# A change to a kernel

A Trainium2 kernel in Tile for eight cores. Each change is traced through the code before it is run; then its result is given, and at the end why.

## The inputs

From the reference program:

~~~python
kernel_name = 'mk_flamingo_gated_d1_seqx_r4_59f3fa'
~~~

The reference program's inputs, by name, type and shape, before any split over the cores:

~~~text
x: bfloat16 [4, 512, 512]
ctx_512: bfloat16 [4, 512, 128]
g_xattn: bfloat16 [1]
g_ffn: bfloat16 [1]
L0_xattn_W_k: bfloat16 [128, 128]
L0_xattn_b_k: bfloat16 [128]
L0_xattn_ln_gamma: bfloat16 [512]
L0_xattn_ln_beta: bfloat16 [512]
L0_ffn_gate_w: bfloat16 [512, 32]
L0_ffn_e_bias: bfloat16 [32]
L0_ffn_Wu: bfloat16 [32, 512, 256]
L0_ffn_Wd: bfloat16 [32, 256, 512]
L0_ffn_Wsu: bfloat16 [512, 1024]
L0_ffn_Wsd: bfloat16 [1024, 512]
~~~

## The kernel

This version passes the check below.

~~~python
from contextlib import ExitStack
import concourse.bass as bass
import concourse.tile as tile
from concourse import mybir
from concourse.libnrt import PhysicalAddress, get_dma_mask_from_physical, logical_to_physical_core_id
BF = mybir.dt.bfloat16
F32 = mybir.dt.float32
I32 = mybir.dt.int32
ALU = mybir.AluOpType
ACT = mybir.ActivationFunctionType
AX = mybir.AxisListType
ENG = mybir.EngineType
NT = 2
NE = 32
ME = 16
C = 32
DEPTH = 4
CAP = 32
MORE = -(-128 // CAP) - 1
PIECES = [(0, 0, 256), (0, 256, 512), (1, 0, 256), (1, 256, 512)]
TURNS = 32
W0, W1, W2 = 6, 2, 10
ISQ = 512 ** -0.5
def input_shard_spec():
    return {
        "x": (("core_a", "core_b"), "hbm", None),
        "ctx_512": (("core_a", "core_b"), None, None),
        "L0_ffn_Wu": ("hbm", None, None),
        "L0_ffn_Wd": ("hbm", None, None),
    }
def kernel(tc, ins, outs):
    nc = tc.nc
    V, S, G, T = nc.vector, nc.scalar, nc.gpsimd, nc.tensor
    x, ctx = ins["x"], ins["ctx_512"]
    out = outs[0]
    with (
        tc.sbuf_pool(name="sb", bufs=1) as sb,
        tc.psum_pool(name="ps", bufs=1) as ps,
        ExitStack() as es,
    ):
        def pt_(tag, shape, dt=F32, bufs=1):
            return ps.tile(shape, dt, name="p_" + tag, tag=tag, bufs=bufs)
        def mm(shape, dt=F32):
            return pt_("mm", shape, dt, 3)
        def hb_(shape, dt=F32):
            return pt_("up", shape, dt, 1)
        rhb = sb.tile([128, NT, 512], BF, name="rhb")
        rpk = sb.tile([128, 2, NT, ME], BF, name="rpk")
        rpt = sb.tile([128, NT, 512], BF, name="rpt")
        every = [sb.tile([128, 8, b - a], BF, name="every%d" % k) for k, (t, a, b) in enumerate(PIECES)]
        cc = es.enter_context(tc.collective(replica_groups=[list(range(8))],
                                            shared_outs=[rhb[:], rpk[:], rpt[:]] + [e[:] for e in every],
                                            sems=4 + 2 * len(PIECES)))
        def to_partner(dst, src, sem):
            for arm in tc.SwitchCoreId([ENG.Pool], n=256):
                d = logical_to_physical_core_id(arm.logical ^ 1, arm.node_id_4)
                pa = PhysicalAddress.from_phys(d)
                s = src(arm.logical % 2) if callable(src) else src
                cc.remote_dma(dst, s, remote_sem=cc.sems[sem], pid=pa.pnc, routing_id=pa.rid,
                              dma_engine_mask=get_dma_mask_from_physical(arm.pa.phys, d))
        xs = sb.tile([128, NT, 512], BF, name="xs")
        wk = sb.tile([128, 128], BF, name="wk")
        cx = sb.tile([128, 4, 128], BF, name="cx")
        gam = sb.tile([128, 512], BF, name="gam")
        bet = sb.tile([128, 512], BF, name="bet")
        ebi = sb.tile([128, NE], BF, name="ebi")
        gx = sb.tile([128, 2], BF, name="gx")
        gate = sb.tile([128, 4, NE], BF, name="gate")
        wsu = sb.tile([128, 4, 1024], BF, name="wsu")
        wsd = sb.tile([128, 8, 512], BF, name="wsd")
        wu = sb.tile([128, ME, 4, 256], BF, name="wu")
        wd = sb.tile([128, ME, 2, 512], BF, name="wd")
        nc.sync.dma_start(out=cx[:], in_=ctx[0].rearrange("(p c) d -> p c d", c=4))
        nc.scalar.dma_start(out=wk[:], in_=ins["L0_xattn_W_k"][:, :])
        nc.sync.dma_start(out=xs[:], in_=x[0].rearrange("(p t) d -> p t d", t=NT))
        nc.sync.dma_start(out=gam[:], in_=ins["L0_xattn_ln_gamma"][:].partition_broadcast(128))
        nc.sync.dma_start(out=gate[:], in_=ins["L0_ffn_gate_w"].rearrange("(c p) e -> p c e", p=128))
        nc.sync.dma_start(out=gx[:, 0:1], in_=ins["g_xattn"][:].partition_broadcast(128))
        nc.sync.dma_start(out=bet[:], in_=ins["L0_xattn_ln_beta"][:].partition_broadcast(128))
        nc.sync.dma_start(out=gx[:, 1:2], in_=ins["g_ffn"][:].partition_broadcast(128))
        nc.sync.dma_start(out=ebi[:], in_=ins["L0_ffn_e_bias"][:].partition_broadcast(128))
        wq = []
        def wload(o, i):
            d = nc.sync.dma_start(out=o, in_=i)
            if len(wq) >= DEPTH:
                tc.add_manual_dep(d.ins, wq[-DEPTH].ins.name,
                                  mybir.DependencyInfo(mybir.DependencyClass.Sync, mybir.DependencyReason.SCHED_ONLY),
                                  reason="bounded queue")
            wq.append(d)
        def load_quad(q):
            for e in range(4 * q, 4 * q + 4):
                wload(wu[:, e], ins["L0_ffn_Wu"][e].rearrange("(c p) i -> p c i", p=128))
            for e in range(4 * q, 4 * q + 4):
                wload(wd[:, e], ins["L0_ffn_Wd"][e].rearrange("(c p) h -> p c h", p=128))
        for c in range(4):
            wload(wsu[:, c], ins["L0_ffn_Wsu"][c * 128:(c + 1) * 128])
        load_quad(0)
        for c in range(4):
            wload(wsd[:, 2 * c:2 * c + 2], ins["L0_ffn_Wsd"][c * 256:(c + 1) * 256].rearrange("(c p) e -> p c e", p=128))
        for q in range(1, ME // 4):
            load_quad(q)
        es.enter_context(tc.manual_schedule(engines={ENG.PE, ENG.Activation, ENG.DVE}))
        warm = sb.tile([128, 1], F32, name="warm")
        mh = sb.tile([128, 1], F32, name="mh")
        onb = sb.tile([128, 512], BF, name="onb")
        ones = sb.tile([128, 128], F32, name="ones")
        idf = sb.tile([128, 128], F32, name="idf")
        idb = sb.tile([128, 128], BF, name="idb")
        tri = sb.tile([128, 128], BF, name="tri")
        iot = sb.tile([128, C, ME], BF, name="iot")
        gsp = sb.tile([128, NT, 8], F32, name="gsp")
        g8 = sb.tile([128, NT, 8], F32, name="g8")
        t8 = sb.tile([128, NT, 8], F32, name="t8")
        V.memset(onb[:], 1.0)
        V.memset(warm[:], 0.0)
        V.memset(mh[:], -0.5)
        V.memset(ones[:], 1.0)
        V.memset(gsp[:], -1.0e30)
        half = V.partition_id() % 2
        own_e, own_h = bass.ds(half * ME, ME), bass.ds(half, 1)
        G.affine_select(out=idb[:], in_=onb[:, 0:128], pattern=[[-1, 128]], base=0, channel_multiplier=1,
                        compare_op=ALU.is_equal, fill=0.0)
        G.affine_select(out=idf[:], in_=ones[:], pattern=[[-1, 128]], base=0, channel_multiplier=1,
                        compare_op=ALU.is_equal, fill=0.0)
        G.affine_select(out=tri[:], in_=onb[:, 0:128], pattern=[[1, 128]], base=0, channel_multiplier=-1,
                        compare_op=ALU.is_gt, fill=0.0)
        G.iota(iot[:], pattern=[[1, C], [0, ME]], base=1, channel_multiplier=0, allow_small_or_imprecise_dtypes=True)
        S.activation(warm[:], warm[:], ACT.Exp)
        def keep_warm(n, tag):
            w = hb_([128, 256]) if tag == "up" else pt_(tag, [128, 256])
            for _ in range(n):
                T.matmul(w[:], onb[:, 0:128], onb[:, 0:256], start=True, stop=True)
        st1 = sb.tile([128, NT, 6], F32, name="st1")
        mv1 = sb.tile([128, NT, 2], F32, name="mv1")
        keep_warm(W0, "a3")
        ctp = mm([128, 4, 128], BF)
        for j in range(4):
            T.transpose(ctp[:, j], cx[:, j], idb[:])
        wkp = hb_([128, 128], BF)
        T.transpose(wkp[:], wk[:], idb[:])
        cxT = sb.tile([128, 512], BF, name="cxT")
        cxc = sb.tile([128, 512], BF, name="cxc")
        csum = sb.tile([128, 1], F32, name="csum")
        cmean = sb.tile([128, 1], F32, name="cmean")
        wkT = sb.tile([128, 128], BF, name="wkT")
        xT = sb.tile([128, 4, NT, 128], BF, name="xT")
        kvcT = sb.tile([128, 512], BF, name="kvcT")
        kv = sb.tile([128, 4, 128], BF, name="kv")
        kvg = sb.tile([128, 512], BF, name="kvg")
        nbet = sb.tile([128, 512], BF, name="nbet")
        oT = sb.tile([128, NT, 128], BF, name="oT")
        sq = sb.tile([128, 512], BF, name="sq")
        S.activation(cxT[:].rearrange("d (p c) -> d c p", c=4), ctp[:], ACT.Copy, accum_out=csum[:])
        V.tensor_copy(wkT[:], wkp[:])
        V.tensor_scalar(cmean[:], csum[:], 1.0 / 512, None, ALU.mult)
        V.tensor_scalar(cxc[:], cxT[:], cmean[:], None, ALU.subtract)
        keep_warm(W1, "a3")
        xtp = [pt_("a%d" % t, [128, 4, 128], BF) for t in range(NT)]
        def x_transposes(t):
            for c in range(4):
                T.transpose(xtp[t][:, c], xs[:, t, c * 128:(c + 1) * 128], idb[:])
        x_transposes(0)
        x_transposes(1)
        kvp = mm([128, 4, 128])
        kvTp = [mm([128, 512]), hb_([128, 512])]
        for j in range(4):
            T.matmul(kvp[:, j], cxc[:, j * 128:(j + 1) * 128], wkT[:], start=True, stop=True)
        for k in range(2):
            T.matmul(kvTp[k][:], wkT[:], cxc[:], start=True, stop=True)
        V.bn_stats(st1[:, 0], xs[:, 0])
        S.copy(xT[:, :, 0], xtp[0][:])
        V.tensor_copy(xT[:, :, 1], xtp[1][:])
        S.copy(kv[:], kvp[:])
        V.scalar_tensor_tensor(kvg[:], kvTp[0][:], -1.0, gam[:], ALU.mult, ALU.mult)
        S.copy(kvcT[:], kvTp[1][:])
        V.bn_stats(st1[:, 1], xs[:, 1])
        gmh = sb.tile([128, NE], F32, name="gmh")
        gtc = sb.tile([128, 4, NE], F32, name="gtc")
        ghl = sb.tile([128, 2, 4, NE], BF, name="ghl")
        lgx = sb.tile([128, NT, NE], F32, name="lgx")
        lg = sb.tile([128, NT, NE], F32, name="lg")
        tg = sb.tile([128, 2], F32, name="tg")
        ep2 = sb.tile([128, NT], F32, name="ep2")
        m3 = sb.tile([128, NT], F32, name="m3")
        nm3 = sb.tile([128, NT], F32, name="nm3")
        eb5 = sb.tile([128, NE], F32, name="eb5")
        op = [mm([128, 128]), pt_("a3", [128, 128])]
        gmp = mm([128, NE])
        scp = [pt_("a%d" % (2 * t), [128, 512]) for t in range(NT)]
        for t in range(NT):
            for c in range(4):
                T.matmul(op[t][:], kv[:, c], xT[:, c, t], start=c == 0, stop=c == 3)
            S.copy(oT[:, t], op[t][:])
        T.matmul(scp[0][:], oT[:, 0], kvcT[:], start=True, stop=True)
        for c in range(4):
            T.matmul(gmp[:], onb[:, 0:128], gate[:, c], start=c == 0, stop=c == 3)
        T.matmul(scp[1][:], oT[:, 1], kvcT[:], start=True, stop=True)
        for t in range(NT):
            V.bn_aggr(mv1[:, t], st1[:, t])
        V.tensor_scalar(ep2[:], mv1[:, :, 1], 5.12e-4, 5.12e-9, ALU.mult, ALU.add)
        x1 = sb.tile([128, NT, 512], F32, name="x1")
        va2 = sb.tile([128, NT], F32, name="va2")
        r2 = sb.tile([128, NT], F32, name="r2")
        va3 = sb.tile([128, NT], F32, name="va3")
        r3 = sb.tile([128, NT], F32, name="r3")
        nmx = sb.tile([128, NT], F32, name="nmx")
        sm = sb.tile([128, NT], F32, name="sm")
        cf = sb.tile([128, NT], F32, name="cf")
        hb = sb.tile([128, NT, 512], BF, name="hb")
        hT = sb.tile([128, 4, NT, 128], BF, name="hT")
        z = [sb.tile([128, 512], F32, name="z", bufs=2) for t in range(NT)]
        nz = [sb.tile([128, 512], F32, name="nz", bufs=2) for t in range(NT)]
        ex = [sb.tile([128, 512], F32, name="ex", bufs=2) for t in range(NT)]
        x1T = [sb.tile([128, 4, 128], F32, name="x1T", bufs=2) for t in range(NT)]
        sg = [pt_("a%d" % (2 * t + 1), [128, 512]) for t in range(NT)]
        for t in range(NT):
            o = slice(t, t + 1)
            S.activation(sq[:], scp[t][:], ACT.Square, scale=ISQ, accum_out=va2[:, o])
            G.tensor_tensor(va2[:, o], va2[:, o], ep2[:, o], ALU.add)
            G.tensor_tensor(r2[:, o], va2[:, o], mh[:], ALU.pow)
        for t in range(NT):
            T.matmul(sg[t][:], oT[:, t], kvg[:], start=True, stop=True)
        S.activation(tg[:], gx[:], ACT.Tanh)
        V.tensor_scalar(gmh[:], gmp[:], 1.0 / 1024, None, ALU.mult)
        V.tensor_scalar(nbet[:], bet[:], -1.0, None, ALU.mult)
        V.scalar_tensor_tensor(gtc[:], gate[:], 0.5, gmh[:].unsqueeze(1).to_broadcast([128, 4, NE]),
                               ALU.mult, ALU.subtract)
        V.tensor_scalar(eb5[:], ebi[:], 0.5, None, ALU.add)
        V.tensor_copy(ghl[:, 0], gtc[:])
        V.scalar_tensor_tensor(m3[:], tg[:, 0:1].to_broadcast([128, NT]), 1.0 / 512, mv1[:, :, 0], ALU.mult, ALU.add)
        V.tensor_tensor(ghl[:, 1], gtc[:], ghl[:, 0], ALU.subtract)
        V.tensor_scalar(nm3[:], m3[:], -ISQ, None, ALU.mult)
        lgxp = mm([128, NT, NE])
        for t in range(NT):
            for k in range(2):
                for c in range(4):
                    T.matmul(lgxp[:, t], xT[:, c, t], ghl[:, k, c], start=(k, c) == (0, 0), stop=(k, c) == (1, 3))
        keep_warm(W2, "up")
        for t in range(NT):
            o = slice(t, t + 1)
            S.mul(z[t][:], sg[t][:], r2[:, o])
            V.tensor_tensor_reduce(nz[t][:], z[t][:], nbet[:], 1.0, 3.0e38, ALU.add, ALU.min, nmx[:, o])
        V.tensor_copy(lgx[:], lgxp[:])
        for t in range(NT):
            o = slice(t, t + 1)
            S.activation(ex[t][:], nz[t][:], ACT.Exp, scale=-1.0, bias=nmx[:, o], accum_out=sm[:, o])
            V.reciprocal(cf[:, o], sm[:, o])
            V.tensor_tensor(cf[:, o], cf[:, o], tg[:, 0:1], ALU.mult)
            V.scalar_tensor_tensor(x1[:, t], ex[t][:], cf[:, o], xs[:, t], ALU.mult, ALU.add)
        lgp = [mm([128, 4, NE]) for t in range(NT)]
        xp = []
        st3 = sb.tile([128, 6], F32, name="st3")
        mv3 = sb.tile([128, 2], F32, name="mv3")
        th = sb.tile([128, NT, NE], F32, name="th")
        for t in range(NT):
            xp.append(pt_("a%d" % t, [128, 4, 128]))
            for c in range(4):
                T.transpose(xp[t][:, c], ex[t][:, c * 128:(c + 1) * 128], idf[:])
            S.copy(x1T[t][:], xp[t][:])
            if t == 0:
                S.activation(sq[:], x1[:, 0], ACT.Square, scale=ISQ, bias=nm3[:, 0:1], accum_out=va3[:, 0:1])
        V.bn_stats(st3[:], x1[:, 1])
        G.tensor_scalar(va3[:, 0:1], va3[:, 0:1], 1e-5, None, ALU.add)
        G.tensor_tensor(r3[:, 0:1], va3[:, 0:1], mh[:], ALU.pow)
        hp = [hb_([128, 4, 128], BF), pt_("a0", [128, 4, 128], BF)]
        sf = sb.tile([128, NT, NE], F32, name="sf")
        m8 = sb.tile([128, NT, 4, 8], F32, name="m8")
        def logits(t, c):
            T.matmul(lgp[t][:], x1T[t][:, c], gtc[:, c].unsqueeze(1).to_broadcast([128, 4, NE]),
                     start=c == 0, stop=c == 3)
        def h_norm(t):
            V.tensor_scalar(hb[:, t], x1[:, t], m3[:, t:t + 1], r3[:, t:t + 1], ALU.subtract, ALU.mult)
        def h_transposes(t):
            for c in range(4):
                T.transpose(hp[t][:, c], hb[:, t, c * 128:(c + 1) * 128], idb[:])
            S.copy(hT[:, :, t], hp[t][:])
        def logits_end(t):
            V.scalar_tensor_tensor(lg[:, t], lgp[t][:, 0], cf[:, t:t + 1], lgx[:, t], ALU.mult, ALU.add)
        def tanh(t):
            S.activation(th[:, t], lg[:, t], ACT.Tanh, scale=r3[:, t:t + 1])
        def group_max(t):
            V.scalar_tensor_tensor(sf[:, t], th[:, t], 0.5, eb5[:], ALU.mult, ALU.add)
            for g in range(4):
                V.max(m8[:, t, g], sf[:, t, 8 * g:8 * g + 8])
        for c in range(4):
            logits(0, c)
        for c in range(3):
            logits(1, c)
        h_norm(0)
        h_transposes(0)
        logits(1, 3)
        V.bn_aggr(mv3[:], st3[:])
        G.tensor_scalar(va3[:, 1:2], mv3[:, 1:2], 1e-5, None, ALU.add)
        G.tensor_tensor(r3[:, 1:2], va3[:, 1:2], mh[:], ALU.pow)
        logits_end(0)
        tanh(0)
        group_max(0)
        logits_end(1)
        tanh(1)
        h_norm(1)
        group_max(1)
        to_partner(rhb[:], hb[:], 0)
        sa = sb.tile([128, 8, NT * 128], BF, name="sa")
        sus = {}
        def shared_up(s2, t, k):
            if s2 not in sus:
                sus[s2] = pt_("a%d" % (2, 3, 1, 2)[s2], [128, 2, NT * 128])
            up, si = sus[s2], s2 * 2 + k
            for c in range(4):
                T.matmul(up[:, k, t * 128:(t + 1) * 128], wsu[:, c, si * 128:(si + 1) * 128], hT[:, c, t],
                         start=c == 0, stop=c == 3)
            if (t, k) == (1, 1):
                sr = sb.tile([128, 2, NT * 128], BF, name="sr", bufs=3)
                S.activation(sr[:], up[:], ACT.Relu)
                if s2 in (0, 3):
                    S.activation(sa[:, 2 * s2:2 * s2 + 2], sr[:], ACT.Square)
                else:
                    G.tensor_tensor(sa[:, 2 * s2:2 * s2 + 2], sr[:], sr[:], ALU.mult)
        shared_up(0, 0, 0)
        shared_up(0, 0, 1)
        h_transposes(1)
        for s2, t, k in [(1, 0, 0), (1, 0, 1), (2, 0, 0), (2, 0, 1), (0, 1, 0), (0, 1, 1), (1, 1, 0), (1, 1, 1), (2, 1, 0)]:
            shared_up(s2, t, k)
        sc = sb.tile([128, NT, NE], F32, name="sc")
        V.tensor_tensor(gsp[:, :, 0:4], m8[:, :, :, 0], m8[:, :, :, 1], ALU.add)
        V.tensor_scalar(sc[:], th[:], 0.5, 0.5, ALU.mult, ALU.add)
        gr = sb.tile([128, NT, 8], F32, name="gr")
        for t in range(NT):
            V.max(g8[:, t], gsp[:, t])
        V.memset(g8[:, :, 2:8], 3.0e38)
        for t in range(NT):
            V.match_replace(gr[:, t], g8[:, t], gsp[:, t], -2.0e30)
        gm = sb.tile([128, NT, 8], F32, name="gm")
        V.tensor_tensor(gm[:], gr[:], gsp[:], ALU.not_equal)
        ma = sb.tile([128, NT, NE], F32, name="ma")
        V.tensor_tensor(ma[:].rearrange("p t (g k) -> p t g k", g=4), sf[:].rearrange("p t (g k) -> p t g k", g=4),
                        gm[:, :, 0:4].unsqueeze(3).to_broadcast([128, NT, 4, 8]), ALU.mult)
        for t in range(NT):
            V.max(t8[:, t], ma[:, t])
        V.memset(t8[:, :, 4:8], 3.0e38)
        mr = sb.tile([128, NT, NE], F32, name="mr")
        for t in range(NT):
            V.match_replace(mr[:, t], t8[:, t], ma[:, t], -2.0e30)
        sel = sb.tile([128, NT, NE], BF, name="sel")
        V.tensor_tensor(sel[:], mr[:], ma[:], ALU.not_equal)
        pop = mm([128, NT, NE])
        T.matmul(pop[:].rearrange("p t e -> p (t e)"), tri[:], sel[:].rearrange("p t e -> p (t e)"), start=True, stop=True)
        shared_up(2, 1, 1)
        pk = sb.tile([128, 2, 2, NT, ME], BF, name="pk")
        mine = sb.tile([128, 2, NT, ME], BF, name="mine")
        P = sb.tile([128, 2, NT, C, ME], BF, name="P")
        Pw = sb.tile([128, 2, NT, ME, C], BF, name="Pw")
        PT = sb.tile([128, 2, NT, 4, 128], BF, name="PT")
        src_h, src_p = [hb, rhb], [mine, rpk]
        def build_P(sd, t, a=0, b=ME):
            V.tensor_tensor(P[:, sd, t, :, a:b], src_p[sd][:, 0, t, a:b].unsqueeze(1).to_broadcast([128, C, b - a]),
                            iot[:, :, a:b], ALU.is_equal)
        def build_Pw(sd, t):
            (G if sd else V).tensor_tensor(Pw[:, sd, t].rearrange("p e s -> p s e"), P[:, sd, t],
                            src_p[sd][:, 1, t].unsqueeze(1).to_broadcast([128, C, ME]), ALU.mult)
        ws = sb.tile([128, NT, NE], F32, name="ws")
        dn = sb.tile([128, NT], F32, name="dn")
        rc = sb.tile([128, NT], F32, name="rc")
        for t in range(NT):
            V.scalar_tensor_tensor(ws[:, t], sc[:, t], 2.5, sel[:, t], ALU.mult, ALU.mult, accum_out=dn[:, t:t + 1])
        V.scalar_tensor_tensor(mine[:, 0], pop[:, :, own_e], 1.0, sel[:, :, own_e], ALU.add, ALU.mult)
        V.tensor_scalar(dn[:], dn[:], 0.4, 1e-20, ALU.mult, ALU.add)
        build_P(0, 0, 0, 4)
        build_P(0, 1, 0, 4)
        build_P(0, 0, 4, ME)
        build_P(0, 1, 4, ME)
        V.reciprocal(rc[:], dn[:])
        for t in range(NT):
            V.scalar_tensor_tensor(pk[:, :, 0, t], pop[:, t].rearrange("p (f e) -> p f e", f=2), 1.0,
                                   sel[:, t].rearrange("p (f e) -> p f e", f=2), ALU.add, ALU.mult)
        acc = [[pt_("a%d" % (2 * sd + t), [128, 512]) for t in range(NT)] for sd in range(2)]
        def build_PT(sd):
            ptp = mm([128, NT, 4, 128], BF)
            for t in range(NT):
                for q in range(4):
                    T.transpose(ptp[:, t, q], Pw[:, sd, t, 4 * q:4 * q + 4].rearrange("p e s -> p (e s)"), idb[:])
            S.copy(PT[:, sd, 0], ptp[:, 0])
            V.tensor_copy(PT[:, sd, 1], ptp[:, 1])
        order = [(0, 0), (0, 1), (1, 0), (1, 1), (1, 2), (1, 3), (0, 2), (0, 3)]
        xgs, ups, ars, ats, yss = {}, {}, {}, {}, {}
        def gather(i):
            sd, q = order[i]
            xg = sb.tile([128, 4, 4, NT, C], BF, name="xg", bufs=2)
            for c2 in range(2):
                gp = mm([128, 2, 4, NT, C])
                for k in range(2):
                    c = 2 * c2 + k
                    for t in range(NT):
                        T.matmul(gp[:, k, :, t], src_h[sd][:, t, c * 128:(c + 1) * 128],
                                 P[:, sd, t, :, 4 * q:4 * q + 4].rearrange("p s e -> p e s"), start=True, stop=True)
                if c2:
                    S.copy(xg[:, 2 * c2:2 * c2 + 2], gp[:])
                else:
                    V.tensor_copy(xg[:, 2 * c2:2 * c2 + 2], gp[:])
            xgs[i] = xg
        def up_(i, split=False, between=None):
            sd, q = order[i]
            xg = xgs[i]
            aR = sb.tile([128, 4, 2, NT, C], BF, name="aR", bufs=2)
            aT = sb.tile([128, 4, 2, NT, C], BF, name="aT", bufs=2)
            ats[i], ars[i] = aT, aR
            for n, js in enumerate([(0, 2), (2, 4)] if split else [(0, 4)]):
                up = (mm if split and n == 0 else hb_)([128, js[1] - js[0], 2, NT * C])
                for j in range(*js):
                    for ic in range(2):
                        for c in range(4):
                            T.matmul(up[:, j - js[0], ic], wu[:, 4 * q + j, c, ic * 128:(ic + 1) * 128],
                                     xg[:, c, j].rearrange("p t s -> p (t s)"), start=c == 0, stop=c == 3)
                S.activation(aR[:, js[0]:js[1]].rearrange("p e i t s -> p (e i t s)"),
                             up[:].rearrange("p e i k -> p (e i k)"), ACT.Relu)
                if split:
                    square(i, js)
                    if n == 0:
                        between()
        def square(i, js=(0, 4)):
            w = slice(*js)
            V.tensor_tensor(ats[i][:, w], ars[i][:, w], ars[i][:, w], ALU.mult)
        def down(i, t, eng=None):
            sd, q = order[i]
            av = ats[i]
            yp = mm([128, 512])
            for ic in range(2):
                for j in range(4):
                    T.matmul(yp[32 * j:32 * j + 32], av[:, j, ic, t], wd[:, 4 * q + j, ic],
                             start=ic == 0, stop=ic == 1, tile_position=(0, 32 * j), skip_group_check=True)
            ys = sb.tile([128, 512], BF, name="ys", bufs=4)
            if (eng or (V, S)[t]) is S:
                S.copy(ys[:], yp[:])
            else:
                V.tensor_copy(ys[:], yp[:])
            yss[i, t] = ys
        def combine(i, t, w=slice(0, 512), last=False):
            sd, q = order[i]
            T.matmul(acc[sd][t][:, w], PT[:, sd, t, q], yss[i, t][:, w], start=q == 0 and (sd, t) != (0, 0),
                     stop=last or sd == 1 and q == 3, skip_group_check=True)
        def shared_down(t, w, a, b):
            for si in range(a, b):
                T.matmul(acc[0][t][:, w], sa[:, si, t * 128:(t + 1) * 128], wsd[:, si, w], start=(t, si) == (0, 0), stop=False,
                         skip_group_check=True)
        po = sb.tile([128, 2, NT, MORE * ME], BF, name="po")
        pw = sb.tile([128, 2, NT, MORE * ME], BF, name="pw")
        Po = sb.tile([128, 2 * NT, C, 4], BF, name="Po")
        Pwo = sb.tile([128, 2 * NT, 4, C], BF, name="Pwo")
        PTo = sb.tile([128, 2 * NT, 128], BF, name="PTo")
        xgo = sb.tile([128, 4, 4, 2 * NT, C], BF, name="xgo")
        aRo = sb.tile([128, 2, 4, 2 * NT, C], BF, name="aRo", tag="nz", bufs=2)
        aTo = sb.tile([128, 2, 4, 2 * NT, C], BF, name="aTo", tag="nz", bufs=2)
        yso = sb.tile([128, 512], BF, name="yso")
        wuo = wsu[:].rearrange("p c (e i) -> p c e i", e=4)
        wdo = sb.tile([128, 4, 2, 512], BF, name="wdo")
        turn = tc.alloc_semaphore("turn")
        def overflow(longest):
            pb = mm([128, 2 * NT, 128], BF)
            b0, b1 = mm([128, 512]), mm([128, 512])
            tiles = [(sd, t) for sd in range(2) for t in range(NT)]
            state = [0, 0]
            def go(eng, *steps):
                eng.wait_ge(turn, state[0] + state[1])
                for f in steps:
                    last = f()
                last.then_inc(turn, 1)
                state[1] += 1
            def pe(*a, **k):
                return lambda: T.matmul(*a, skip_group_check=True, **k)
            with tc.tile_critical(name="overflow", sync_engine=ENG.PE):
                for sd in range(2):
                    for r in range(MORE):
                        go(V, lambda: V.tensor_scalar(po[:, sd, :, ME * r:ME * r + ME], src_p[sd][:, 0],
                                                      float(CAP * (r + 1)), None, ALU.subtract),
                           lambda: V.tensor_copy(pw[:, sd, :, ME * r:ME * r + ME], src_p[sd][:, 1]))
                base = state[1]
                with nc.Fori(0, ((longest - 1) // CAP) * 4, engines=[ENG.PE, ENG.Activation, ENG.DVE]) as o:
                    state[:] = [o * TURNS + base, 0]
                    for sd in range(2):
                        bc = [a[:, sd, :, bass.ds(o * 4, 4)].unsqueeze(2).to_broadcast([128, NT, C, 4]) for a in (po, pw)]
                        w = slice(2 * sd, 2 * sd + 2)
                        go(V, lambda: V.tensor_tensor(Po[:, w], bc[0],
                                                      iot[:, :, 0:4].unsqueeze(1).to_broadcast([128, NT, C, 4]), ALU.is_equal))
                        go(V, lambda: V.tensor_tensor(Pwo[:, w].rearrange("p a e s -> p a s e"), Po[:, w], bc[1], ALU.mult))
                    go(V, lambda: V.tensor_copy(wuo, wu[:, bass.ds((o % 4) * 4, 4)]),
                       lambda: V.tensor_copy(wdo[:], wd[:, bass.ds((o % 4) * 4, 4)]))
                    go(T, *[lambda a=a: T.transpose(pb[:, a], Pwo[:, a].rearrange("p e s -> p (e s)"), idb[:])
                            for a in range(4)])
                    go(S, lambda: S.copy(PTo[:], pb[:]))
                    for c in range(4):
                        gp = b0[:].rearrange("p (e a s) -> p e a s", e=4, a=4)
                        go(T, *[pe(gp[:, :, a], src_h[sd][:, t, c * 128:(c + 1) * 128],
                                   Po[:, a].rearrange("p s e -> p e s"), start=True, stop=True)
                                for a, (sd, t) in enumerate(tiles)])
                        go(V, lambda: V.tensor_copy(xgo[:, c], gp))
                    for ic in range(2):
                        go(T, *[pe(b1[:, 128 * j:128 * j + 128], wuo[:, j, c, ic * 128:(ic + 1) * 128],
                                   xgo[:, c, j].rearrange("p a s -> p (a s)"), start=c == 0, stop=c == 3)
                                for j in range(4) for c in range(4)])
                        go(S, lambda: S.activation(aRo[:, ic].rearrange("p e a s -> p (e a s)"), b1[:], ACT.Relu))
                    go(V, lambda: V.tensor_tensor(aTo[:], aRo[:], aRo[:], ALU.mult))
                    for a, (sd, t) in enumerate(tiles):
                        go(T, *[pe(b0[32 * j:32 * j + 32], aTo[:, ic, j, a], wdo[:, j, ic],
                                   start=ic == 0, stop=ic == 1, tile_position=(0, 32 * j))
                                for ic in range(2) for j in range(4)])
                        go(S, lambda: S.copy(yso[:], b0[:]))
                        go(T, pe(acc[sd][t][:], PTo[:, a], yso[:], start=False, stop=False))
                    assert state[1] == TURNS
        full = slice(0, 512)
        shared_down(0, full, 0, 2)
        gather(0)
        for t in range(NT):
            V.tensor_scalar(pk[:, :, 1, t], ws[:, t].rearrange("p (f e) -> p f e", f=2), rc[:, t:t + 1], None, ALU.mult)
        V.tensor_copy(mine[:, 1].unsqueeze(1), pk[:, own_h, 1])
        to_partner(rpk[:], lambda h: pk[:, 1 - h], 1)
        cc.wait_inc(cc.sems[0], 16, acquire=[rhb[:]])
        cc.wait_inc(cc.sems[1], 16, acquire=[rpk[:]])
        build_Pw(0, 0)
        build_Pw(0, 1)
        for t in range(NT):
            for k in range(2):
                shared_up(3, t, k)
        shared_down(0, full, 2, 4)
        up_(0)
        gather(1)
        square(0)
        build_PT(0)
        fl = sb.tile([128, 2, NT * ME], BF, name="fl")
        cnt = sb.tile([1, 1], I32, name="cnt")
        for t in range(NT):
            build_P(1, t, 0, 4)
        for t in range(NT):
            build_P(1, t, 4, ME)
        for sd in range(2):
            V.tensor_scalar(fl[:, sd], src_p[sd][:, 0].rearrange("p t e -> p (t e)"), 0.5, None, ALU.is_gt)
        for t in range(NT):
            build_Pw(1, t)
        shared_down(0, full, 4, 6)
        up_(1)
        gather(2)
        square(1)
        shared_down(0, full, 6, 8)
        for i in range(2):
            for t in range(NT):
                down(i, t)
        for i in (2, 4):
            up_(i)
            gather(i + 1)
            square(i)
            for j in (i - 2, i - 1):
                for t in range(NT):
                    combine(j, t)
            if i == 2:
                build_PT(1)
            up_(i + 1)
            gather(i + 2)
            square(i + 1)
            for j in (i, i + 1):
                for t in range(NT):
                    down(j, t)
            if i == 2:
                flp = mm([1, 2 * NT * ME])
                T.matmul(flp[:], onb[:, 0:1], fl[:].rearrange("p a b -> p (a b)"), start=True, stop=True)
                V.tensor_reduce(cnt[:], flp[:], AX.X, ALU.max)
        longest = nc.values_load(cnt[:], engines=[ENG.PE, ENG.Activation, ENG.DVE], min_val=0, max_val=128,
                                 skip_runtime_bounds_check_because="a count of the tokens of one tile")
        with tc.If(longest > CAP):
            overflow(longest)
        px = [sb.tile([128, 512], BF, name="px%d" % t) for t in range(NT)]
        xr = [sb.tile([128, 512], F32, name="xr%d" % t, tag="z", bufs=2) for t in range(NT)]
        ob = [sb.tile([128, b - a], BF, name="ob%d" % k) for k, (t, a, b) in enumerate(PIECES)]
        def exchange(t):
            V.tensor_scalar(px[t][:], acc[1][t][:], tg[:, 1:2], None, ALU.mult)
            to_partner(rpt[:, t], px[t][:], 2 + t)
            cc.wait_inc(cc.sems[2 + t], 16, acquire=[rpt[:, t]])
            for t_, a, b in PIECES:
                if t_ == t:
                    G.tensor_tensor(xr[t][:, a:b], rpt[:, t, a:b], x1[:, t, a:b], ALU.add)
        def finish(k, src):
            t, a, b = PIECES[k]
            V.scalar_tensor_tensor(ob[k][:], src, tg[:, 1:2], xr[t][:, a:b], ALU.mult, ALU.add)
        combine(4, 0)
        combine(5, 0)
        exchange(0)
        gather(7)
        V.scalar_tensor_tensor(x1[:, 1], acc[0][1][:], tg[:, 1:2], x1[:, 1], ALU.mult, ALU.add)
        up_(6)
        square(6)
        up_(7, True, lambda: combine(4, 1))
        combine(5, 1)
        exchange(1)
        down(6, 0, S)
        down(7, 0, S)
        last = [pt_("a%d" % (2 + n), [128, 256]) for n in range(2)]
        def second(n, si):
            for k in si:
                T.matmul(last[n][:], sa[:, k, 128:256], wsd[:, k, 256 * n:256 * n + 256], start=k == 0, stop=False)
        def second_combine(n):
            for i in (6, 7):
                T.matmul(last[n][:], PT[:, 0, 1, order[i][1]], yss[i, 1][:, 256 * n:256 * n + 256],
                         start=False, stop=i == 7)
        second(0, range(0, 4))
        combine(6, 0)
        combine(7, 0, full, True)
        finish(0, acc[0][0][:, 0:256])
        finish(1, acc[0][0][:, 256:512])
        down(6, 1, S)
        down(7, 1, S)
        second(0, range(4, 8))
        second(1, range(0, 3))
        second_combine(0)
        finish(2, last[0][:])
        second(1, range(3, 8))
        second_combine(1)
        finish(3, last[1][:])
        of = out[:, :, :].rearrange("b i d -> (b i) d").rearrange("(r p t) d -> r t p d", t=NT, p=128)
        for arm in tc.SwitchCoreId([ENG.Pool, ENG.SP], n=256):
            r = arm.logical % 8
            if r:
                dst = logical_to_physical_core_id(arm.logical - r, arm.node_id_4)
                pa = PhysicalAddress.from_phys(dst)
                mask = get_dma_mask_from_physical(arm.pa.phys, dst)
                for k in range(len(PIECES)):
                    cc.remote_dma(every[k][:, r], ob[k][:], remote_sem=cc.sems[4 + 2 * k + r // 4], pid=pa.pnc,
                                  routing_id=pa.rid, dma_engine_mask=mask)
            else:
                cc.wait_entry_barrier(synchronizes=[e[:] for e in every])
                inc = [0, 0]
                for q in range(1, 8):
                    inc[q // 4] += bin(get_dma_mask_from_physical(
                        logical_to_physical_core_id(arm.logical + q, arm.node_id_4), arm.pa.phys)).count("1")
                for k, (t, a, b) in enumerate(PIECES):
                    if k == 0:
                        for j in range(2):
                            nc.sync.dma_start(out=of[0, 0, :, PIECES[j][1]:PIECES[j][2]], in_=ob[j][:])
                    elif k > 1:
                        nc.sync.dma_start(out=of[0, t, :, a:b], in_=ob[k][:])
                    for g, (lo, hi) in enumerate([(1, 4), (4, 8)]):
                        cc.wait_inc(cc.sems[4 + 2 * k + g], inc[g], acquire=[every[k][:, lo:hi]])
                        nc.sync.dma_start(out=of[lo:hi, t, :, a:b].rearrange("r p d -> p r d"), in_=every[k][:, lo:hi])
~~~

## The check

Each version is built for the chip and then run in the instruction-level simulator with its race detector on. The run must end, and the outputs must be finite and agree with the reference within bounds. A version can fail by a data race, a semaphore race, a deadlock, NaN or inf, wrong values, a read of memory that it has not written, or a refusal by the build. The simulator fills memory that was never written with NaN and refuses most reads of bytes that still belong to an earlier tile. Tile gives a tile its slot at its first write; tiles of one tag take their slots in the order in which the code first writes them, while other ready work may be reordered; a deadlock over slots is found when the kernel is built.

## Change 1, to the kernel above

~~~diff
--- before.py
+++ after.py
@@ -278,27 +278,28 @@
             V.scalar_tensor_tensor(lg[:, t], lgp[t][:, 0], cf[:, t:t + 1], lgx[:, t], ALU.mult, ALU.add)
         def tanh(t):
             S.activation(th[:, t], lg[:, t], ACT.Tanh, scale=r3[:, t:t + 1])
-        def group_max(t):
+        def sf_(t):
             V.scalar_tensor_tensor(sf[:, t], th[:, t], 0.5, eb5[:], ALU.mult, ALU.add)
-            for g in range(4):
-                V.max(m8[:, t, g], sf[:, t, 8 * g:8 * g + 8])
         for c in range(4):
             logits(0, c)
         for c in range(3):
             logits(1, c)
         h_norm(0)
+        tanh(0)
         h_transposes(0)
+        tanh(1)
         logits(1, 3)
         V.bn_aggr(mv3[:], st3[:])
         G.tensor_scalar(va3[:, 1:2], mv3[:, 1:2], 1e-5, None, ALU.add)
         G.tensor_tensor(r3[:, 1:2], va3[:, 1:2], mh[:], ALU.pow)
         logits_end(0)
-        tanh(0)
-        group_max(0)
+        sf_(0)
         logits_end(1)
-        tanh(1)
         h_norm(1)
-        group_max(1)
+        sf_(1)
+        for t in range(NT):
+            for g in range(4):
+                V.max(m8[:, t, g], sf[:, t, 8 * g:8 * g + 8])
         to_partner(rhb[:], hb[:], 0)
         sa = sb.tile([128, 8, NT * 128], BF, name="sa")
         sus = {}
~~~

### Trace

1. The diff by hunk. First part: `group_max(t)` becomes `sf_(t)`, which keeps only the write of `sf[:, t]`; the four `V.max` into `m8[:, t, g]` leave the helper. Second part: `tanh(0)` moves up between `h_norm(0)` and `h_transposes(0)`, and `tanh(1)` between `h_transposes(0)` and `logits(1, 3)`. They touch `lg`, `r3` and `th` on the Scalar engine. Third part: `group_max(0)` and `group_max(1)` become `sf_(0)` and `sf_(1)`, with `h_norm(1)` still between. Fourth part: a double loop issues eight `V.max` after `sf_(1)`. No tag, shape, PSUM bank or manual semaphore changes.

2. The `V.max` regrouping. Does `m8` still receive all eight groups before its reader? For t=0, g=0 it reads `sf[:, 0, 0:8]`; for t=0, g=3, `sf[:, 0, 24:32]`; for t=1, g=3, `sf[:, 1, 24:32]`. Both `sf` halves are written by `sf_(0)` and `sf_(1)` ahead of the loop on the same queue. The reader, `V.tensor_tensor(gsp[:, :, 0:4], m8[:, :, :, 0], m8[:, :, :, 1], ALU.add)`, comes later on Vector. Same-engine hazards get their semaphores from Tile. This hunk closes on those lines.

3. `h_norm(1)` between the two `sf_` calls. It reads `x1[:, 1]`, `m3[:, 1:2]` and `r3[:, 1:2]`. The last is written by `G.tensor_tensor(r3[:, 1:2], va3[:, 1:2], mh[:], ALU.pow)`, which stands above it. It writes `hb[:, 1]`, read by `h_transposes(1)` and `to_partner(rhb[:], hb[:], 0)`, both below. Order kept.

4. The moved `tanh(0)`. Its body is `S.activation(th[:, t], lg[:, t], ACT.Tanh, scale=r3[:, t:t + 1])`. For t=0 the scale `r3[:, 0:1]` was written by the Pool `pow` right after `V.bn_stats(st3[:], x1[:, 1])`, before this point. Who writes `lg[:, 0]`? The tile is made by `lg = sb.tile([128, NT, NE], F32, name="lg")`. Earlier writes of similar name go to `lgx` (`V.tensor_copy(lgx[:], lgxp[:])`) and to the PSUM tiles `lgp`; neither is `lg`. The only writer is `V.scalar_tensor_tensor(lg[:, t], lgp[t][:, 0], ...)` in `logits_end`. `logits_end(0)` is issued after `logits(1, 3)`, the `bn_aggr` and the two Pool operations, below the new place of `tanh(0)`.

5. Could the tracer order the Tanh after that write anyway? Dependencies follow the traced order: a read traced before a write makes the write wait on the read, not the reverse. Scalar, Vector and Tensor are also under `tc.manual_schedule(engines={ENG.PE, ENG.Activation, ENG.DVE})`, so Scalar keeps the code's order. The Tanh therefore precedes the first write of `lg` on every schedule. The tile has no slot by a write at that moment either; what stands in those bytes is either unwritten or another tile's. Suspicion followed to a failure.

6. The moved `tanh(1)`. It reads `lg[:, 1]`, whose writer `logits_end(1)` is again below. It also reads `r3[:, 1:2]`, whose Pool write comes after `V.bn_aggr(mv3[:], st3[:])`, below too. That is a second pair of reads ahead of their only writers, in columns that nothing wrote before. `r3` as a tile has its slot from column 0, so the column itself is simply unwritten.

7. Does something make the early read harmless? `th` is read by `sf_` and by `V.tensor_scalar(sc[:], th[:], 0.5, 0.5, ...)`, and no later Tanh rewrites `th`. The result feeds the selection and the weights, so the value is live, not discarded. The ready operands of the Tanh are otherwise legal: SBUF input, a [128,1] scale, SBUF output.

8. Could a cycle come first? `h_transposes(0)` copies on Scalar after `tanh(0)`; `tanh(0)` waits only for `r3[:, 0:1]`, since `lg` has no producer yet. `logits_end(0)` then waits for the Tanh as a write after a read, which is earlier in order. No printed line closes a loop, though a tile first met by a read could be rejected while slots are handed out; the printed lines do not show that.

9. Weighing: the read of `lg[:, 0]` before any write is certain on every schedule and comes before any numerical consequence such as NaN in `th`. The forecast is a failure by a read of memory that was never written, first at `tanh(0)`; NaN or a build-time refusal are lesser possibilities.

Verdict before the run: it reads memory that it has not written, or goes out of bounds (chance of passing: 2 in 100).

### Result

The version read memory that it had not written, or went out of bounds.

~~~text
concourse.bass_interp.WorkerFailure: Worker process crashed during simulation: 1 (exit code 1), 2 (exit code 1), 3 (exit code 1), 4 (exit code 1), 5 (exit code 1), 6 (exit code 1), 7 (exit code 1), 8 (exit code 1)
Worker 1 raised RuntimeError: Attempt to read data for sbuf tensor lg_261 (id: 54) accessed memory that's uninitialized
(The other workers' errors are in this exception's `raised`, and on stderr.)
~~~

## Trying a fix

Steps 4 and 5 found it: `lg_261` is the tile `lg`, which `tanh(0)` reads before `logits_end(0)`. Step 6 names the same slip for `tanh(1)`, with `r3[:, 1:2]` too. Each Tanh has to follow its own `logits_end`; only those two moved lines are at fault.

~~~diff
--- before.py
+++ after.py
@@ -286,7 +286,5 @@
             logits(1, c)
         h_norm(0)
-        tanh(0)
         h_transposes(0)
-        tanh(1)
         logits(1, 3)
         V.bn_aggr(mv3[:], st3[:])
@@ -294,6 +292,8 @@
         G.tensor_tensor(r3[:, 1:2], va3[:, 1:2], mh[:], ALU.pow)
         logits_end(0)
+        tanh(0)
         sf_(0)
         logits_end(1)
+        tanh(1)
         h_norm(1)
         sf_(1)
~~~

Each Tanh now follows the write of its `lg` column and of its `r3` column, and each `sf_` follows its Tanh. The eight `V.max` stay regrouped after `sf_(1)` and before the read of `m8`. The remaining difference from the passing kernel is that four maxima of tile 0 run later on Vector, in distinct columns of `m8`. No count or space total changes, so a hidden second fault is unlikely. Chance of passing: 97 in 100.

The patched version passed the check.

The run confirms that each Tanh placed after its `logits_end` cures the fault with the eight `V.max` still regrouped; the patched version was not run on a chip. It gives up the part of the change that moved both Tanh calls earlier. `tanh(0)` could instead rise together with `logits_end(0)`, since the last write of `lgp[0]` stands before `h_norm(0)` in the code.

## Why change 1 failed

The rule is that in straight code a read does not wait for a write traced after it; a write traced after it waits for the read instead. The failed run bears it out: `lg` was read although its only writer, `logits_end`, stood below in the code. Before the change, `logits_end(t)` stood ahead of `tanh(t)` for both tiles. On a chip, by the code, `th` would be computed from leftover bytes and spoil the selection and the weights; that version was not run on a chip.

The trace in hindsight. The forecast was right, and by the real cause. Step 4 decided it, by searching for the writer of `lg` and finding only `logits_end`; step 5 turned that into a failure by the traced order, and step 6 added the two early reads of `tanh(1)`. The words "second pair" in step 6 miscount, since `tanh(0)` has one early read, `lg[:, 0]`. Step 8's doubt about a refusal while slots are handed out is settled for this version, since the run reached the simulation. The message names the tensor and not the instruction, but the code settles the first reader: only the two Tanh calls read `lg`, and the Scalar engine keeps the code's order, so `tanh(0)` comes first. The regrouped `V.max` loop of step 2 and the place of `h_norm(1)` in step 3 stay in the patched version, which passes.

To carry over. When a change moves a call to a small helper earlier, list every operand the helper reads and find the writer of each above the new place; a writer traced below cannot be waited for.
